# Selective state-space block plus feed-forward block with modulation gates

A Trainium2 kernel in raw Bass, and a series of changes to it. Each change is traced through the code, then its result is given.

The kernel walks B batches of NB blocks of 128 rows in a three-stage software pipeline. In each `part`, block `f` is projected, block `s` is scanned in eight units, and block `b` goes through the output and feed-forward stage. Each of the five engines runs its own program over the same sequence of `part` calls, and named semaphores, whose counts in `part` are computed from the block index, order the exchanges. Nine per-block buffers have two slots chosen by block parity, while `yx`, `state`, `xn` and the two dense PSUM banks are single and are reused under waits. The vector engine does the scans and the gating, the tensor engine the projections and state sums, the scalar engine the exponentials and affine steps, GpSimd the elementwise products, and the sync engine the DMAs.

## The inputs

The reference program's inputs, by name, type and shape:

~~~text
L0_attn_x: float32 [4, 4096, 512]
L0_attn_w_in: float32 [1024, 512]
L0_attn_b_in: float32 [1024]
L0_attn_w_dt: float32 [512, 512]
L0_attn_b_dt: float32 [512]
L0_attn_A_log: float32 [512, 16]
L0_attn_w_B: float32 [16, 512]
L0_attn_b_B: float32 [16]
L0_attn_w_C: float32 [16, 512]
L0_attn_b_C: float32 [16]
L0_attn_D: float32 [512]
L0_attn_w_out: float32 [512, 512]
L0_attn_b_out: float32 [512]
L0_attn_gamma: float32 [512]
L0_attn_beta: float32 [512]
L0_ffn_Win: float32 [512, 64]
L0_ffn_bin_: float32 [64]
L0_ffn_W1: float32 [64, 16]
L0_ffn_b1: float32 [64, 16]
L0_ffn_W2: float32 [64, 16]
L0_ffn_b2: float32 [64]
L0_ffn_Wout: float32 [64, 512]
L0_ffn_bout: float32 [512]
L0_c: float32 [4, 512]
L0_wmod: float32 [512, 3072]
~~~

## The kernel

This version passes the check below.

~~~python
def build_program(nc, ap, B, L, D, N, M, INNER):
    import concourse.bass as bass
    from concourse import mybir
    from contextlib import ExitStack
    f32 = mybir.dt.float32
    f32r = mybir.dt.float32r
    ALU = mybir.AluOpType
    ACT = mybir.ActivationFunctionType
    T = 128
    P = 128
    KD = D // P
    NB = L // T
    U = 64
    SU = T // U
    UNITS = KD * SU
    G = T // 32
    HN = N // 2
    J = INNER // 2
    EPS = 1e-5
    ctx = ExitStack()
    with ctx:
        def sb(name, shape, dt=f32):
            return ctx.enter_context(nc.sbuf_tensor(name, shape, dt))
        def pb(name, shape):
            return ctx.enter_context(nc.psum_tensor(name, shape, f32))
        def sem(name):
            return ctx.enter_context(nc.semaphore(name))
        w_in = sb("w_in_t", [P, KD, 2 * D])
        w_dt = sb("w_dt_t", [P, KD, D])
        w_out = sb("w_out_t", [P, KD, D])
        w_cb = sb("w_cb_t", [P, KD, 2 * N])
        win2 = sb("win2", [P, KD, 2 * M])
        ident = sb("ident", [P, P])
        mask = sb("mask", [P, 32])
        sel_c = sb("sel_c", [2 * 32, N, P], f32r)
        rows = sb("rows", [64 + 2 * N, D])
        ones = sb("ones", [64, P])
        sel_b_t = sb("sel_b", [64 + 2 * N, N])
        b_out, bout_g = rows[0:1, :], rows[32:33, :]
        b_rep = rows[64:64 + 2 * N, :].rearrange("p (g q t) -> p g q t", g=G, q=4)
        sel_b = sel_b_t[64:64 + 2 * N, :]
        b_in = sb("b_in_col", [P, 2 * KD])
        b_dt = sb("b_dt_col", [P, KD])
        d_skip = sb("d_skip_col", [P, KD])
        b_cb = sb("b_cb_col", [2 * N, 1])
        neg_a = sb("neg_a", [P, KD, N])
        w1 = sb("w1", [P, J])
        b1 = sb("b1", [P, J])
        w2 = sb("w2", [P, J])
        b2 = sb("b2", [P, 1])
        bin2 = sb("bin2", [P, 1])
        c_t = sb("c_t", [P, KD, B])
        c_tmp = sb("c_tmp", [P, KD, B])
        mod_all = sb("mod_all", [P, 4 * KD, B])
        mod = sb("mod", [P, 4 * KD])
        gain = sb("gain", [P, D])
        shift = sb("shift", [P, D])
        wout_g = sb("wout_g", [P, D])
        x_in = sb("x_in", [P, 2, D])
        x_res = sb("x_res", [P, 2, D])
        xn = sb("xn", [P, D])
        h_t = sb("h_t", [P, 2, KD, T])
        xs_t = sb("xs_t", [P, 2, KD, T])
        sz_t = sb("sz_t", [P, 2, KD, T])
        ez = ev = sb("ez", [P, KD, T])
        v_t = u_t = sb("v_t", [P, KD, T])
        dt_t = sb("dt_t", [P, 2, KD, T])
        u_hi = sb("u_hi", [P, D], f32r)
        u_lo = sb("u_lo", [P, D], f32r)
        u_st = sb("u_st", [P, 2, G, D], f32r)
        cb_t = sb("cb_t", [2 * N, T])
        c_st = sb("c_st", [2 * 32, T], f32r)
        b_st = sb("b_st", [P, G, N], f32r)
        b_dg = sb("b_dg", [P, 2, G, N, 32], f32r)
        c_bc = sb("c_bc", [P, 2, N, T])
        decay = sb("decay", [P, KD, SU, N, U])
        dec0 = sb("dec0", [P, SU, N])
        carry = sb("carry", [P, N])
        hs = sb("hs", [P, 4, N, U])
        state = sb("state", [P, KD, N])
        pr = sb("pr", [P, 2, N, T])
        yx = sb("yx", [P, T])
        xn2 = xn
        h2_t = sb("h2_t", [P, KD, T])
        rel = sb("rel", [P, J, T])
        t1 = rel[:, 0:D // T, :].rearrange("p a b -> p (a b)")
        gm = sb("gm", [P, T])
        st = [sb(f"st{n}", [P, 6]) for n in range(3)]
        mv = [sb(f"mv{n}", [P, 2]) for n in range(3)]
        lv = [sb(f"lv{n}", [P, 1]) for n in range(3)]
        rstd = [sb(f"rstd{n}", [P, 1]) for n in range(3)]
        eps = sb("eps", [P, 1])
        idle = sb("idle", [P, 1])
        work = decay[:, :, :, :, :].rearrange("p a b c d -> p (a b c d)")
        wm4 = work[:, 0:KD * 4 * D].rearrange("p (k n) -> p k n", k=KD)
        wmg = work[:, 0:KD * 2 * D].rearrange("p (k n) -> p k n", k=KD)
        row = lambda n: work[:, (2 * KD + n) * D:(2 * KD + n + 1) * D]
        gamma_b, beta_b, wout_b, bout_b, sign, gate_a, gate_b = (row(n) for n in range(7))
        c_rep = row(7).rearrange("p (k n) -> p k n", k=KD)
        b_ps = pb("b_ps", [P, 2, N * U])
        dn = [pb(f"dense{n}", [P, 512]) for n in range(2)]
        y_ps = [pb(f"y_ps{n}", [P, 512]) for n in range(2)]
        names = """w_loaded b2_loaded wm_loaded wmg_loaded rows_loaded x_loaded_even x_loaded_odd ust_loaded stored_even stored_odd
        const_zeroed const_masks sel_copied neg_done scal_done c_exp c_one c_rcp silu_c mods_ps mods_done
        c_rep_done gates_ps sign_done gate_done gates_done batch_ready
        st0_done mv0_done lv0_done rstd0_done xn_done xt_ps h_done xs_ps xs_done v_ps v_done ab_done ev_done
        lnv_done dt_done u_done u_ps uhi_done ulo_done z_ps z_done ez_done ez1_done ezr_done sz_done
        cb_ps cb_done chi_done clo_done brep_done bst_ps bhi_done blo_done bdg_done cbc_ps cbc_done xres_done
        dec_done dec0_done dec_zeroed carry_done b_ps_done b_fixed scan_done state_saved prod_done y_ps_done
        yx_done yz_done
        pre_ps st1_done mv1_done lv1_done rstd1_done t1_done tg_done x1_done st2_done mv2_done lv2_done
        rstd2_done xn2_done x2t_ps h2_done s_ps rel_done gm_done out_ps out_done""".split()
        S = {n: sem(n) for n in names}
        x_loaded = [S["x_loaded_even"], S["x_loaded_odd"]]
        stored = [S["stored_even"], S["stored_odd"]]
        Q = 16
        def x_count(k, p):
            return k * (Q // 2) + (Q - p * (Q // 2))
        N_WEIGHTS = 4 + 5 * 2 + 6
        N_UST = 4 * G
        blk = ctx.enter_context(nc.Block(no_gpsimd_drain=True))
        def batches(eng, start, part):
            with eng.Fori(0, B) as batch:
                start(batch)
                k = batch * NB
                part(k, None, None, 1)
                part(k + 1, k, None, 0)
                with eng.Fori(0, (NB - 2) // 2) as pair:
                    for m in (1, 2):
                        s = k + pair * 2 + m
                        part(s + 1, s, s - 1, m % 2)
                part(None, k + (NB - 1), k + (NB - 2), 1)
                part(None, None, k + (NB - 1), 0)
        @blk.sync
        def _(sp):
            def load(dst, src):
                sp.dma_start(dst, src).then_inc(S["w_loaded"], Q)
            load(w_in[:, :, :], ap["w_in_t"].rearrange("(k p) n -> p k n", p=P))
            load(w_dt[:, :, :], ap["w_dt_t"].rearrange("(k p) n -> p k n", p=P))
            load(w_out[:, :, :], ap["w_out_t"].rearrange("(k p) n -> p k n", p=P))
            load(w_cb[:, :, :], ap["w_cb_t"].rearrange("(k p) n -> p k n", p=P))
            for h in range(2):
                load(win2[:, :, h * M:(h + 1) * M], ap["Win"].rearrange("(k p) n -> p k n", p=P))
                load(bin2[h * M:(h + 1) * M, :], ap["bin"].rearrange("(p a) -> p a", a=1))
                for dst, src in ((w1, "W1"), (b1, "b1"), (w2, "W2")):
                    load(dst[h * M:(h + 1) * M, :], ap[src][:, h * J:(h + 1) * J])
            load(b_out, ap["b_out"].rearrange("(a n) -> a n", a=1))
            load(b_in[:, :], ap["b_in_c"])
            load(b_dt[:, :], ap["b_dt_c"])
            load(d_skip[:, :], ap["D_c"])
            load(b_cb[:, :], ap["b_cb"].rearrange("(p a) -> p a", a=1))
            load(neg_a[:, :, :], ap["A_log_c"])
            sp.dma_start(c_t[:, :, :], ap["c_t"]).then_inc(S["c_exp"], Q)
            sp.wait_ge(S["const_zeroed"], 6)
            sp.dma_start(b2[0:M, :], ap["b2"].rearrange("(p a) -> p a", a=1)).then_inc(S["b2_loaded"], Q)
            sp.wait_ge(S["sel_copied"], 1)
            for n, v in enumerate((0, 1, 3, 4)):
                sp.dma_start(wm4[:, :, n * D:(n + 1) * D],
                             ap["wmod"][:, v * D:(v + 1) * D].rearrange("(k p) n -> p k n", p=P)
                             ).then_inc(S["wm_loaded"], Q)
            sp.wait_ge(S["mods_ps"], 1)
            def load_x(k, p):
                sp.dma_start(x_in[:, p, :], ap["x"][bass.ds(k * T, T), :]).then_inc(x_loaded[p], Q)
            def start(batch):
                sp.wait_ge(S["out_done"], batch * NB)
                for n, v in enumerate((2, 5)):
                    sp.dma_start(wmg[:, :, n * D:(n + 1) * D],
                                 ap["wmod"][:, v * D:(v + 1) * D].rearrange("(k p) n -> p k n", p=P)
                                 ).then_inc(S["wmg_loaded"], Q)
                for dst, src in ((gamma_b, "gamma"), (beta_b, "beta"), (bout_b, "bout")):
                    sp.dma_start(dst, ap[src].rearrange("(a n) -> a n", a=1).to_broadcast([P, D])
                                 ).then_inc(S["rows_loaded"], Q)
                for h in range(2):
                    sp.dma_start(wout_b[h * M:(h + 1) * M, :], ap["Wout"]).then_inc(S["rows_loaded"], Q)
                load_x(batch * NB, 0)
                load_x(batch * NB + 1, 1)
            def part(f, s, b, p, more=True):
                q = 1 - p
                if s is not None and more:
                    sp.wait_ge(S["xn_done"], s + 1)
                    sp.wait_ge(S["xres_done"], s + 1)
                    load_x(s + 2, p)
                if f is not None:
                    sp.wait_ge(S["uhi_done"], f + 1)
                    sp.wait_ge(S["ulo_done"], f + 1)
                    for quad, src in enumerate((u_hi, u_hi, u_lo, u_lo)):
                        for g in range(G):
                            sp.dma_start(u_st[32 * quad:32 * quad + 32, q, g, :].bitcast(f32),
                                         src[32 * g:32 * g + 32, :].bitcast(f32)).then_inc(S["ust_loaded"], Q)
                if b is not None:
                    sp.wait_ge(S["out_done"], b + 1)
                    sp.dma_start(ap["out"][bass.ds(b * T, T), :], x_res[:, q, :]).then_inc(stored[q], Q)
            with sp.Fori(0, B) as batch:
                start(batch)
                k = batch * NB
                part(k, None, None, 1)
                part(k + 1, k, None, 0)
                with sp.Fori(0, (NB - 4) // 2) as pair:
                    for m in (1, 2):
                        s = k + pair * 2 + m
                        part(s + 1, s, s - 1, m % 2)
                part(k + (NB - 2), k + (NB - 3), k + (NB - 4), 1)
                part(k + (NB - 1), k + (NB - 2), k + (NB - 3), 0, more=False)
                part(None, k + (NB - 1), k + (NB - 2), 1, more=False)
                part(None, None, k + (NB - 1), 0)
            for n in range(2):
                sp.wait_ge(stored[n], Q * B * NB // 2)
        @blk.gpsimd
        def _(gp):
            f_sel = work[0:64, 0:N * P].rearrange("p (n c) -> p n c", n=N)
            for t, v in ((ident, 0.0), (mask, 0.0), (sel_b_t, 0.0), (ones, 1.0), (b2, 0.0)):
                gp.memset(t[:, :], v).then_inc(S["const_zeroed"], 1)
            gp.memset(f_sel, 0.0).then_inc(S["const_zeroed"], 1)
            gp.wait_ge(S["const_zeroed"], 6)
            def select(view, base, pattern, n):
                gp.affine_select(out=view, in_=view, compare_op=ALU.not_equal, fill=1.0, base=base,
                                 pattern=pattern, channel_multiplier=1).then_inc(S["const_masks"], 1)
                gp.wait_ge(S["const_masks"], n)
            select(ident[:, :], 0, [[-1, P]], 1)
            for q in range(4):
                select(mask[:, :], -32 * q, [[-1, 32]], 2 + q)
            select(sel_b, -N, [[-1, N]], 6)
            for q in range(2):
                select(f_sel, -32 * q, [[-1, N], [0, P]], 7 + q)
            def start(batch):
                gp.wait_ge(S["batch_ready"], batch + 1)
                for n in range(2):
                    gp.wait_ge(stored[n], batch * (NB * Q // 2))
            def part(f, s, b, p):
                q = 1 - p
                for u in range(UNITS):
                    j, half = u // SU, u % SU
                    if s is not None:
                        gp.wait_ge(S["scan_done"], s * UNITS + (u + 1))
                        if u == 0:
                            gp.wait_ge(S["cbc_done"], s * 4 + 4)
                        if half == 0 and (b is not None or j >= 2):
                            gp.wait_ge(S["y_ps_done"], s * KD + (j - 1))
                        gp.tensor_tensor(pr[:, j % 2, :, half * U:(half + 1) * U], hs[:, u % 4, :, :],
                                         c_bc[:, p, :, half * U:(half + 1) * U], ALU.mult
                                         ).then_inc(S["prod_done"], 1)
                    if u == 3 and b is not None:
                        gp.wait_ge(S["t1_done"], b + 1)
                        gp.tensor_tensor(t1[:, :], t1[:, :], gain[:, :], ALU.mult).then_inc(S["tg_done"], 1)
                        gp.wait_ge(S["tg_done"], b + 1)
                        gp.tensor_tensor(x_res[:, q, :], x_res[:, q, :], t1[:, :], ALU.add
                                         ).then_inc(S["x1_done"], 1)
                    if u == 5 and s is not None:
                        gp.wait_ge(x_loaded[p], x_count(s, p))
                        if b is not None:
                            gp.wait_ge(stored[p], s * (Q // 2) - p * (Q // 2))
                        gp.tensor_tensor(x_res[:, p, :], x_in[:, p, :], shift[:, :], ALU.add
                                         ).then_inc(S["xres_done"], 1)
                    if u == 6 and f is not None:
                        gp.wait_ge(S["dt_done"], f + 1)
                        gp.wait_ge(S["u_ps"], f)
                        gp.tensor_tensor(u_t[:, :, :], dt_t[:, q, :, :], xs_t[:, q, :, :], ALU.mult
                                         ).then_inc(S["u_done"], 1)
            batches(gp, start, part)
        @blk.tensor
        def _(pe):
            mm = nc.tensor.matmul
            pe.wait_ge(S["w_loaded"], Q * N_WEIGHTS)
            pe.wait_ge(S["const_masks"], 8)
            pe.wait_ge(S["silu_c"], 1)
            pe.wait_ge(S["wm_loaded"], Q * 4)
            for m in range(4 * KD):
                for j in range(KD):
                    last = mm(dn[0][:, m * B:(m + 1) * B], wm4[:, j, m * P:(m + 1) * P], c_t[:, j, :],
                              start=(j == 0), stop=(j == KD - 1))
            last.then_inc(S["mods_ps"], 1)
            pe.wait_ge(S["mods_done"], 2)
            def start(batch):
                pe.wait_ge(S["c_rep_done"], batch + 1)
                pe.wait_ge(S["wmg_loaded"], batch * (2 * Q) + 2 * Q)
                pe.wait_ge(S["out_done"], batch * NB)
                for n in range(2):
                    for j in range(KD):
                        last = mm(dn[n][:, :], c_rep[:, j, :], wmg[:, j, n * D:(n + 1) * D],
                                  start=(j == 0), stop=(j == KD - 1))
                last.then_inc(S["gates_ps"], 1)
                pe.wait_ge(S["batch_ready"], batch + 1)
            def scan_input(s, p, u, first):
                j, half = u // SU, u % SU
                if u == 0:
                    pe.wait_ge(S["bdg_done"], s + 1)
                    pe.wait_ge(S["ust_loaded"], s * (Q * N_UST) + Q * N_UST)
                if u >= 2 or not first:
                    pe.wait_ge(S["scan_done"], s * UNITS + (u - 1))
                for g in range(2):
                    for h in range(2):
                        bank = b_ps[:, u % 2, h * 512:(h + 1) * 512].rearrange("p (n t) -> p n t", t=U)
                        last = mm(bank[:, :, g * 32:(g + 1) * 32],
                                  u_st[:, p, 2 * half + g, j * P:(j + 1) * P],
                                  b_dg[:, p, 2 * half + g, h * HN:(h + 1) * HN, :], start=True, stop=True)
                last.then_inc(S["b_ps_done"], 1)
            def sum_states(s, j, first):
                pe.wait_ge(S["prod_done"], s * UNITS + SU * (j + 1))
                if j >= 2 or not first:
                    pe.wait_ge(S["yx_done"], s * KD + (j - 1))
                for n in range(N):
                    last = mm(y_ps[j % 2][:, 0:T], ident[:, :], pr[:, j % 2, n, :], start=(n == 0),
                              stop=(n == N - 1))
                last.then_inc(S["y_ps_done"], 1)
            def transpose4(dst, src, ready):
                for j in range(KD):
                    last = nc.tensor.transpose(dst[:, j * P:(j + 1) * P], src[:, j * P:(j + 1) * P], ident[:, :])
                last.then_inc(ready, 1)
            def project(dst, w, col, src, ready):
                for m in range(KD):
                    for j in range(KD):
                        last = mm(dst[:, m * T:(m + 1) * T], w[:, j, col + m * P:col + (m + 1) * P], src[:, j, :],
                                  start=(j == 0), stop=(j == KD - 1))
                last.then_inc(ready, 1)
            def part(f, s, b, p):
                q = 1 - p
                first = b is None
                if s is not None:
                    scan_input(s, p, 0, first)
                for u in range(UNITS):
                    if s is not None and u + 1 < UNITS:
                        scan_input(s, p, u + 1, first)
                    if u == 0 and b is not None:
                        sum_states(b, KD - 1, False)
                    if u in (3, 5, 7) and s is not None:
                        sum_states(s, (u - 3) // 2, first)
                    if u == 1 and f is not None:
                        if s is not None:
                            pe.wait_ge(S["cbc_done"], s * 4 + 4)
                        if b is not None:
                            pe.wait_ge(S["out_done"], b)
                        pe.wait_ge(S["xn_done"], f + 1)
                        transpose4(dn[1], xn, S["xt_ps"])
                    if u == 2 and b is not None:
                        if s is not None:
                            pe.wait_ge(S["z_done"], s + 1)
                        else:
                            pe.wait_ge(S["h2_done"], b * KD)
                        pe.wait_ge(S["yz_done"], b * KD + KD)
                        mm(dn[0][:, :], ones[0:1, :], b_out, start=True, stop=False)
                        for j in range(KD):
                            mm(dn[0][:, j * P:(j + 1) * P], h_t[:, q, j, :], ident[:, :], start=False, stop=False)
                        for j in range(KD):
                            last = mm(dn[0][:, :], sz_t[:, q, j, :], w_out[:, j, :], start=False,
                                      stop=(j == KD - 1))
                        last.then_inc(S["pre_ps"], 1)
                    if u == 3 and f is not None:
                        if b is not None:
                            pe.wait_ge(S["t1_done"], b + 1)
                        elif s is not None:
                            pe.wait_ge(S["z_done"], s + 1)
                        pe.wait_ge(S["h_done"], f * KD + KD)
                        project(dn[0], w_in, 0, h_t[:, q, :, :], S["xs_ps"])
                    if u == 4 and f is not None:
                        pe.wait_ge(S["xs_done"], f + 1)
                        project(dn[1], w_dt, 0, xs_t[:, q, :, :], S["v_ps"])
                    if u == 5 and f is not None:
                        pe.wait_ge(S["v_done"], f + 1)
                        for j in range(KD):
                            last = mm(dn[1][0:2 * N, 0:T], w_cb[:, j, :], xs_t[:, q, j, :], start=(j == 0),
                                      stop=(j == KD - 1))
                        last.then_inc(S["cb_ps"], 1)
                    if u == 5 and b is not None:
                        if f is not None:
                            pe.wait_ge(S["xs_done"], f + 1)
                        pe.wait_ge(S["t1_done"], b + 1)
                        pe.wait_ge(S["xn2_done"], b + 1)
                        transpose4(dn[0], xn2, S["x2t_ps"])
                    if u == 6 and f is not None:
                        pe.wait_ge(S["brep_done"], f + 1)
                        for g in range(G):
                            last = mm(dn[1][:, T + g * N:T + (g + 1) * N],
                                      b_rep[:, g, :, :].rearrange("p a b -> p (a b)"), sel_b,
                                      start=True, stop=True)
                        last.then_inc(S["bst_ps"], 1)
                        pe.wait_ge(S["clo_done"], f + 1)
                        pe.wait_ge(S["blo_done"], f * 2 + 2)
                        for c in range(4):
                            if c == 1:
                                if b is not None:
                                    pe.wait_ge(S["h2_done"], b * KD + KD)
                                else:
                                    pe.wait_ge(S["xs_done"], f + 1)
                            if c >= 2:
                                pe.wait_ge(S["cbc_done"], f * 4 + (c - 1))
                            for n in range(4):
                                last = mm(dn[(c + 1) % 2][:, n * T:(n + 1) * T], sel_c[:, 4 * c + n, :], c_st[:, :],
                                          start=True, stop=True)
                            last.then_inc(S["cbc_ps"], 1)
                    if u == 6 and b is not None:
                        if f is not None:
                            pe.wait_ge(S["cbc_done"], f * 4 + 3)
                        else:
                            pe.wait_ge(S["out_done"], b)
                        pe.wait_ge(S["h2_done"], b * KD + KD)
                        for j in range(KD):
                            last = mm(dn[1][:, 0:T], win2[:, j, :], h2_t[:, j, :], start=(j == 0),
                                      stop=(j == KD - 1))
                        last.then_inc(S["s_ps"], 1)
                    if u == 7 and f is not None:
                        pe.wait_ge(S["cbc_done"], f * 4 + 4)
                        pe.wait_ge(S["u_done"], f + 1)
                        transpose4(dn[0], u_t[:, :, :].rearrange("p a b -> p (a b)"), S["u_ps"])
                        pe.wait_ge(S["ulo_done"], f + 1)
                        project(dn[0], w_in, D, h_t[:, q, :, :], S["z_ps"])
                    if u == 7 and b is not None:
                        pe.wait_ge(S["gm_done"], b * J + J)
                        mm(dn[1][:, :], gm[:, :], wout_g[:, :], start=True, stop=False)
                        mm(dn[1][:, :], ones[32:33, :], bout_g, start=False, stop=True).then_inc(S["out_ps"], 1)
            batches(pe, start, part)
        @blk.scalar
        def _(act):
            A = nc.scalar.activation
            nc.scalar.preload_act_table_set("natural_log_exp_and_others")
            act.wait_ge(S["w_loaded"], Q * N_WEIGHTS)
            A(neg_a[:, :, :], neg_a[:, :, :], ACT.Exp).then_inc(S["neg_done"], 1)
            act.wait_ge(S["c_exp"], Q)
            A(c_tmp[:, :, :], c_t[:, :, :], ACT.Exp, scale=-1.0).then_inc(S["c_exp"], 1)
            def start(batch):
                act.wait_ge(S["scal_done"], 1)
                act.wait_ge(S["batch_ready"], batch + 1)
            def decays(k, p, j, h, first):
                if h == 0:
                    if j == 0:
                        act.wait_ge(S["dt_done"], k + 1)
                    if not first:
                        act.wait_ge(S["scan_done"], k * UNITS + (SU * (j + 1) - UNITS))
                for n in range(h * HN, (h + 1) * HN):
                    last = A(decay[:, j, :, n, :], dt_t[:, p, j, :].rearrange("p (s t) -> p s t", s=SU), ACT.Exp,
                             scale=neg_a[:, j, n:n + 1])
                last.then_inc(S["dec_done"], 1)
            def inv_std(n, k):
                act.wait_ge(S[f"mv{n}_done"], k + 1)
                A(lv[n][:, :], mv[n][:, 1:2], ACT.Ln, bias=eps[:, :]).then_inc(S[f"lv{n}_done"], 1)
                act.wait_ge(S[f"lv{n}_done"], k + 1)
                A(rstd[n][:, :], lv[n][:, :], ACT.Exp, scale=-0.5).then_inc(S[f"rstd{n}_done"], 1)
            def modulate(dst, psum, done, scale, shift_):
                for j in range(KD):
                    A(dst[:, j, :], psum[:, j * T:(j + 1) * T], ACT.Identity, scale=mod[:, scale + j:scale + j + 1],
                      bias=mod[:, shift_ + j:shift_ + j + 1]).then_inc(done, 1)
            def part(f, s, b, p):
                q = 1 - p
                first = b is None
                for u in range(UNITS):
                    if u == 0 and f is not None:
                        inv_std(0, f)
                    if u < UNITS - SU and s is not None:
                        decays(s, p, u // SU + 1, u % SU, first)
                    if u >= UNITS - SU and f is not None:
                        decays(f, q, 0, u % SU, s is None)
                    if u == 2 and f is not None:
                        act.wait_ge(S["xt_ps"], f + 1)
                        if b is not None:
                            act.wait_ge(S["pre_ps"], b + 1)
                        modulate(h_t[:, q, :, :], dn[1], S["h_done"], KD, 0)
                    if u == 2 and b is not None:
                        inv_std(1, b)
                    if u == 4 and b is not None:
                        inv_std(2, b)
                    if u == 5 and f is not None:
                        act.wait_ge(S["v_done"], f + 1)
                        act.wait_ge(S["sz_done"], f)
                        A(ev[:, :, :], v_t[:, :, :], ACT.Abs).then_inc(S["ab_done"], 1)
                        act.wait_ge(S["ab_done"], f + 1)
                        A(ev[:, :, :], ev[:, :, :], ACT.Exp, scale=-1.0).then_inc(S["ev_done"], 1)
                        act.wait_ge(S["ev_done"], f + 1)
                        A(ev[:, :, :], ev[:, :, :], ACT.Ln, bias=1.0).then_inc(S["lnv_done"], 1)
                        act.wait_ge(S["cb_ps"], f + 1)
                        act.wait_ge(S["brep_done"], f)
                        A(cb_t[:, :], dn[1][0:2 * N, 0:T], ACT.Identity, bias=b_cb[:, :]).then_inc(S["cb_done"], 1)
                    if u == 5 and b is not None:
                        act.wait_ge(S["x2t_ps"], b + 1)
                        act.wait_ge(S["s_ps"], b)
                        modulate(h2_t, dn[0], S["h2_done"], 3 * KD, 2 * KD)
                    if u == 6 and f is not None:
                        if b is not None:
                            act.wait_ge(S["prod_done"], b * UNITS + UNITS)
                        for c in range(4):
                            act.wait_ge(S["cbc_ps"], f * 4 + (c + 1))
                            A(c_bc[:, q, 4 * c:4 * c + 4, :], dn[(c + 1) % 2][:, :].rearrange("p (n t) -> p n t", n=4),
                              ACT.Copy).then_inc(S["cbc_done"], 1)
                    if u == 6 and b is not None:
                        act.wait_ge(S["s_ps"], b + 1)
                        act.wait_ge(S["gm_done"], b * J)
                        for j in range(J):
                            A(rel[:, j, :], dn[1][:, 0:T], ACT.Relu, scale=w1[:, j:j + 1], bias=b1[:, j:j + 1]
                              ).then_inc(S["rel_done"], 1)
                    if u == 7 and f is not None:
                        act.wait_ge(S["u_ps"], f + 1)
                        act.wait_ge(S["ust_loaded"], f * (Q * N_UST))
                        A(u_hi[:, :], dn[0][:, :], ACT.Copy).then_inc(S["uhi_done"], 1)
                        act.wait_ge(S["z_done"], f + 1)
                        act.wait_ge(S["dt_done"], f + 1)
                        A(ez[:, :, :], sz_t[:, q, :, :], ACT.Exp, scale=-1.0).then_inc(S["ez_done"], 1)
            batches(act, start, part)
        @blk.vector
        def _(dve):
            V = nc.vector
            def inc(ins, name, v):
                ins.then_inc(S[name], 1)
                dve.wait_ge(S[name], v)
            dve.wait_ge(S["const_masks"], 8)
            V.tensor_copy(sel_c[:, :, :], work[0:64, 0:N * P].rearrange("p (n c) -> p n c", n=N)
                          ).then_inc(S["sel_copied"], 1)
            V.memset(eps[:, :], EPS)
            dve.wait_ge(S["c_exp"], Q + 1)
            V.tensor_scalar(c_tmp[:, :, :], c_tmp[:, :, :], 1.0, None, ALU.add).then_inc(S["c_one"], 1)
            dve.wait_ge(S["c_one"], 1)
            V.reciprocal(c_tmp[:, :, :], c_tmp[:, :, :]).then_inc(S["c_rcp"], 1)
            dve.wait_ge(S["c_rcp"], 1)
            V.tensor_tensor(c_t[:, :, :], c_t[:, :, :], c_tmp[:, :, :], ALU.mult).then_inc(S["silu_c"], 1)
            dve.wait_ge(S["neg_done"], 1)
            V.tensor_scalar(neg_a[:, :, :], neg_a[:, :, :], -1.0, None, ALU.mult)
            dve.wait_ge(S["w_loaded"], Q * N_WEIGHTS)
            dve.wait_ge(S["b2_loaded"], Q)
            V.scalar_tensor_tensor(b1[:, :], w1[:, :], bin2[:, :], b1[:, :], ALU.mult, ALU.add
                                   ).then_inc(S["scal_done"], 1)
            dve.wait_ge(S["mods_ps"], 1)
            for n, plus in enumerate((0.0, 1.0, 0.0, 1.0)):
                last = V.tensor_scalar(mod_all[:, n * KD:(n + 1) * KD, :],
                                       dn[0][:, n * KD * B:(n + 1) * KD * B].rearrange("p (m b) -> p m b", b=B),
                                       plus, None, ALU.add)
            last.then_inc(S["mods_done"], 2)
            def start(batch):
                dve.wait_ge(S["mods_done"], 2)
                dve.wait_ge(S["silu_c"], 1)
                V.tensor_copy(c_rep[:, :, :], c_t[:, :, bass.ds(batch, 1)].to_broadcast([P, KD, P])
                              ).then_inc(S["c_rep_done"], 1)
                V.tensor_copy(mod[:, :], mod_all[:, :, bass.ds(batch, 1)].rearrange("p m b -> p (m b)"))
                V.memset(state[:, :, :], 0.0)
                dve.wait_ge(S["rows_loaded"], batch * (5 * Q) + 5 * Q)
                dve.wait_ge(S["gates_ps"], batch + 1)
                for n, gate in enumerate((gate_a, gate_b)):
                    V.tensor_scalar(sign, dn[n][:, :], 0.0, 2.0, ALU.is_ge, ALU.mult).then_inc(S["sign_done"], 1)
                    dve.wait_ge(S["sign_done"], batch * 6 + (3 * n + 1))
                    V.tensor_scalar(sign, sign, -1.0, None, ALU.add).then_inc(S["sign_done"], 1)
                    dve.wait_ge(S["sign_done"], batch * 6 + (3 * n + 2))
                    V.tensor_tensor(gate, sign, dn[n][:, :], ALU.mult).then_inc(S["sign_done"], 1)
                    dve.wait_ge(S["sign_done"], batch * 6 + (3 * n + 3))
                    V.scalar_tensor_tensor(gate, gate, 0.25, sign, ALU.max, ALU.mult).then_inc(S["gate_done"], 1)
                    dve.wait_ge(S["gate_done"], batch * 2 + (n + 1))
                V.tensor_tensor(gain[:, :], gate_a, gamma_b, ALU.mult)
                V.tensor_tensor(shift[:, :], gate_a, beta_b, ALU.mult)
                V.tensor_tensor(wout_g[:, :], gate_b, wout_b, ALU.mult)
                V.tensor_tensor(bout_g, gate_b[32:33, :], bout_b[32:33, :], ALU.mult
                                ).then_inc(S["batch_ready"], 1)
                dve.wait_ge(S["batch_ready"], batch + 1)
            def scan_unit(s, p, u, first):
                j, half = u // SU, u % SU
                if half == 0:
                    dve.wait_ge(S["dec_done"], s * (2 * KD) + (2 * j + 2))
                    V.tensor_copy(dec0[:, :, :], decay[:, j, :, :, 0]).then_inc(S["dec0_done"], 1)
                    dve.wait_ge(S["dec0_done"], s * KD + (j + 1))
                    V.memset(decay[:, j, :, :, 0], 0.0).then_inc(S["dec_zeroed"], 1)
                    if not first:
                        dve.wait_ge(S["state_saved"], s * KD + (j + 1 - KD))
                    before = state[:, j, :]
                else:
                    before = hs[:, (u - 1) % 4, :, U - 1]
                    dve.wait_ge(S["scan_done"], s * UNITS + u)
                V.tensor_tensor(carry[:, :], dec0[:, half, :], before, ALU.mult).then_inc(S["carry_done"], 1)
                dve.wait_ge(S["carry_done"], s * UNITS + (u + 1))
                dve.wait_ge(S["b_ps_done"], s * UNITS + (u + 1))
                inputs = b_ps[:, u % 2, :]
                heads = inputs.rearrange("p (n t) -> p n t", t=U)[:, :, 0]
                V.tensor_tensor(heads, heads, carry[:, :], ALU.add).then_inc(S["b_fixed"], 1)
                dve.wait_ge(S["b_fixed"], s * UNITS + (u + 1))
                dve.wait_ge(S["dec_zeroed"], s * KD + (j + 1))
                if u >= 4 or not first:
                    dve.wait_ge(S["prod_done"], s * UNITS + (u - 3))
                V.tensor_tensor_scan(hs[:, u % 4, :, :].rearrange("p n t -> p (n t)"),
                                     decay[:, j, half, :, :].rearrange("p n t -> p (n t)"), inputs, 0.0,
                                     ALU.mult, ALU.add).then_inc(S["scan_done"], 1)
                if half == SU - 1:
                    dve.wait_ge(S["scan_done"], s * UNITS + (u + 1))
                    V.tensor_copy(state[:, j, :], hs[:, u % 4, :, U - 1]).then_inc(S["state_saved"], 1)
            def gate_y(s, p, j):
                dve.wait_ge(S["yz_done"], s * KD + j)
                dve.wait_ge(S["y_ps_done"], s * KD + (j + 1))
                V.scalar_tensor_tensor(yx[:, :], xs_t[:, p, j, :], d_skip[:, j:j + 1], y_ps[j % 2][:, 0:T],
                                       ALU.mult, ALU.add).then_inc(S["yx_done"], 1)
                dve.wait_ge(S["yx_done"], s * KD + (j + 1))
                V.tensor_tensor(sz_t[:, p, j, :], sz_t[:, p, j, :], yx[:, :], ALU.mult).then_inc(S["yz_done"], 1)
            def moments(n, k, src):
                V.bn_stats(st[n][:, :], src).then_inc(S[f"st{n}_done"], 1)
                dve.wait_ge(S[f"st{n}_done"], k + 1)
                V.memset(idle[:, :], 0.0)
                V.bn_aggr(mv[n][:, :], st[n][:, :]).then_inc(S[f"mv{n}_done"], 1)
            def normalize(n, k, dst, src, done):
                dve.wait_ge(S[f"rstd{n}_done"], k + 1)
                V.tensor_scalar(dst, src, mv[n][:, 0:1], rstd[n][:, :], ALU.subtract, ALU.mult).then_inc(done, 1)
            def bias4(dst, psum, bias, done):
                V.tensor_tensor(dst, psum[:, :].rearrange("p (k t) -> p k t", k=KD),
                                bias.unsqueeze(2).to_broadcast([P, KD, T]), ALU.add).then_inc(done, 1)
            def part(f, s, b, p):
                q = 1 - p
                first = b is None
                for u in range(UNITS):
                    if u == 0 and f is not None:
                        dve.wait_ge(x_loaded[q], x_count(f, q))
                        dve.wait_ge(S["xn_done"], f)
                        moments(0, f, x_in[:, q, :])
                    if u == 0 and s is not None:
                        dve.wait_ge(S["ez_done"], s + 1)
                        V.tensor_scalar(ez[:, :, :], ez[:, :, :], 1.0, None, ALU.add).then_inc(S["ez1_done"], 1)
                        dve.wait_ge(S["ez1_done"], s + 1)
                        V.reciprocal(ez[:, :, :], ez[:, :, :]).then_inc(S["ezr_done"], 1)
                        dve.wait_ge(S["ezr_done"], s + 1)
                        V.tensor_tensor(sz_t[:, p, :, :], sz_t[:, p, :, :], ez[:, :, :], ALU.mult
                                        ).then_inc(S["sz_done"], 1)
                        dve.wait_ge(S["sz_done"], s + 1)
                    if u == 1 and b is not None:
                        gate_y(b, q, KD - 1)
                    if u == 1 and f is not None:
                        dve.wait_ge(S["xt_ps"], f)
                        if b is not None:
                            dve.wait_ge(S["x2t_ps"], b)
                        normalize(0, f, xn[:, :], x_in[:, q, :], S["xn_done"])
                    if u == 3 and b is not None:
                        dve.wait_ge(S["gm_done"], b * J)
                        normalize(1, b, t1[:, :], dn[0][:, :], S["t1_done"])
                    if u == 4 and f is not None:
                        dve.wait_ge(S["xs_ps"], f + 1)
                        bias4(xs_t[:, q, :, :], dn[0], b_in[:, 0:KD], S["xs_done"])
                    if u == 4 and s is not None:
                        gate_y(s, p, 0)
                    if u == 5 and b is not None:
                        if f is not None:
                            dve.wait_ge(S["xt_ps"], f + 1)
                        normalize(2, b, xn2[:, :], x_res[:, q, :], S["xn2_done"])
                    if u == 5 and f is not None:
                        dve.wait_ge(S["v_ps"], f + 1)
                        dve.wait_ge(S["u_ps"], f)
                        bias4(v_t[:, :, :], dn[1], b_dt[:, :], S["v_done"])
                    if u == 6 and s is not None:
                        gate_y(s, p, 1)
                    if u == 6 and f is not None:
                        dve.wait_ge(S["cb_done"], f + 1)
                        dve.wait_ge(S["cbc_ps"], f * 4)
                        V.tensor_copy(c_st[0:32, :], cb_t[:, :]).then_inc(S["chi_done"], 1)
                        dve.wait_ge(S["chi_done"], f + 1)
                        V.tensor_tensor(c_st[32:64, :], cb_t[:, :], c_st[0:32, :].bitcast(f32), ALU.subtract
                                        ).then_inc(S["clo_done"], 1)
                        dve.wait_ge(S["bst_ps"], f)
                        V.tensor_copy(b_rep,
                                      cb_t[:, :].rearrange("p (g o t) -> p g o t", g=G, o=1
                                                           ).to_broadcast([2 * N, G, 4, 32])
                                      ).then_inc(S["brep_done"], 1)
                    if s is not None:
                        scan_unit(s, p, u, first)
                    if u == 2 and b is not None:
                        dve.wait_ge(S["pre_ps"], b + 1)
                        moments(1, b, dn[0][:, :])
                    if u == 4 and b is not None:
                        dve.wait_ge(S["x1_done"], b + 1)
                        moments(2, b, x_res[:, q, :])
                    if u == 5 and f is not None:
                        dve.wait_ge(S["lnv_done"], f + 1)
                        V.scalar_tensor_tensor(dt_t[:, q, :, :].rearrange("p k t -> p (k t)"),
                                               v_t[:, :, :].rearrange("p k t -> p (k t)"), 0.0,
                                               ev[:, :, :].rearrange("p k t -> p (k t)"), ALU.max, ALU.add
                                               ).then_inc(S["dt_done"], 1)
                    if u == 6 and f is not None:
                        dve.wait_ge(S["bst_ps"], f + 1)
                        dve.wait_ge(S["bdg_done"], f)
                        src = dn[1][:, T:T + G * N].rearrange("p (g n) -> p g n", g=G)
                        V.tensor_copy(b_st[:, :, :], src).then_inc(S["bhi_done"], 1)
                        dve.wait_ge(S["bhi_done"], f + 1)
                        for quad in (1, 3):
                            rows = slice(32 * quad, 32 * quad + 32)
                            V.tensor_tensor(b_st[rows, :, :], src[rows], b_st[rows, :, :].bitcast(f32),
                                            ALU.subtract).then_inc(S["blo_done"], 1)
                        dve.wait_ge(S["blo_done"], f * 2 + 2)
                        for g in range(G):
                            last = V.tensor_tensor(
                                b_dg[:, q, g, :, :], mask[:, :].unsqueeze(1).to_broadcast([P, N, 32]),
                                b_st[:, g, :].bitcast(f32).unsqueeze(2).to_broadcast([P, N, 32]), ALU.mult)
                        last.then_inc(S["bdg_done"], 1)
                    if u == 7 and b is not None:
                        dve.wait_ge(S["rel_done"], b * J + J)
                        dve.wait_ge(S["out_ps"], b)
                        V.tensor_scalar(gm[:, :], rel[:, 0, :], w2[:, 0:1], b2[:, :], ALU.mult, ALU.add
                                        ).then_inc(S["gm_done"], 1)
                        for j in range(1, J):
                            dve.wait_ge(S["gm_done"], b * J + j)
                            V.scalar_tensor_tensor(gm[:, :], rel[:, j, :], w2[:, j:j + 1], gm[:, :], ALU.mult,
                                                   ALU.add).then_inc(S["gm_done"], 1)
                    if u == 7 and f is not None:
                        dve.wait_ge(S["uhi_done"], f + 1)
                        V.tensor_tensor(u_lo[:, :], dn[0][:, :], u_hi[:, :].bitcast(f32), ALU.subtract
                                        ).then_inc(S["ulo_done"], 1)
                        dve.wait_ge(S["z_ps"], f + 1)
                        bias4(sz_t[:, q, :, :], dn[0], b_in[:, KD:2 * KD], S["z_done"])
                    if u == 7 and b is not None:
                        dve.wait_ge(S["out_ps"], b + 1)
                        V.tensor_tensor(x_res[:, q, :], x_res[:, q, :], dn[1][:, :], ALU.add
                                        ).then_inc(S["out_done"], 1)
                    if u == 7 and s is not None:
                        gate_y(s, p, 2)
            batches(dve, start, part)
def kernel(L0_attn_x, L0_attn_w_in, L0_attn_b_in, L0_attn_w_dt, L0_attn_b_dt, L0_attn_A_log, L0_attn_w_B,
           L0_attn_b_B, L0_attn_w_C, L0_attn_b_C, L0_attn_D, L0_attn_w_out, L0_attn_b_out, L0_attn_gamma,
           L0_attn_beta, L0_ffn_Win, L0_ffn_bin_, L0_ffn_W1, L0_ffn_b1, L0_ffn_W2, L0_ffn_b2, L0_ffn_Wout,
           L0_ffn_bout, L0_c, L0_wmod):
    import numpy as np
    import concourse.bacc as bacc
    from concourse import mybir
    from concourse.bass_utils import run_bass_kernel_spmd
    B, L, D = L0_attn_x.shape
    N = L0_attn_A_log.shape[1]
    M, INNER = L0_ffn_W1.shape
    P = 128
    a = np.asarray
    columns = lambda v: a(v).reshape(-1, P).T
    arrays = {
        "x": a(L0_attn_x).reshape(B * L, D),
        "w_in_t": a(L0_attn_w_in).T, "w_dt_t": a(L0_attn_w_dt).T, "w_out_t": a(L0_attn_w_out).T,
        "w_cb_t": np.concatenate([a(L0_attn_w_C), a(L0_attn_w_B)]).T,
        "b_cb": np.concatenate([a(L0_attn_b_C), a(L0_attn_b_B)]),
        "b_in_c": columns(L0_attn_b_in), "b_dt_c": columns(L0_attn_b_dt), "D_c": columns(L0_attn_D),
        "A_log_c": a(L0_attn_A_log).reshape(-1, P, N).transpose(1, 0, 2),
        "b_out": L0_attn_b_out, "gamma": L0_attn_gamma, "beta": L0_attn_beta,
        "Win": L0_ffn_Win, "bin": L0_ffn_bin_, "W1": L0_ffn_W1, "b1": L0_ffn_b1, "W2": L0_ffn_W2,
        "b2": L0_ffn_b2, "Wout": L0_ffn_Wout, "bout": L0_ffn_bout,
        "c_t": a(L0_c).T.reshape(-1, P, B).transpose(1, 0, 2), "wmod": L0_wmod,
    }
    arrays = {n: np.ascontiguousarray(v) for n, v in arrays.items()}
    nc = bacc.Bacc("TRN2", target_bir_lowering=False, num_devices=1)
    ap = {n: nc.dram_tensor(f"in_{n}", v.shape, mybir.dt.from_np(v.dtype), kind="ExternalInput").ap()
          for n, v in arrays.items()}
    ap["out"] = nc.dram_tensor("out_dram", (B * L, D), mybir.dt.float32, kind="ExternalOutput").ap()
    build_program(nc, ap, B, L, D, N, M, INNER)
    r = run_bass_kernel_spmd(nc, [{f"in_{n}": v for n, v in arrays.items()}], core_ids=[0])
    return r.results[0]["out_dram"].reshape(B, L, D)
~~~

## The check

Each version is built for the chip and then run in the instruction-level simulator with its race detector on. The run must end, and the outputs must be finite and agree with the reference within bounds. A version can fail by a data race (a PSUM bank conflict among them), a semaphore race, a deadlock, NaN or inf, wrong values, a read of memory that it has not written, or a refusal by the build. The simulator fills memory that was never written with NaN and refuses most reads of bytes that still belong to an earlier tile.

## Change 1, to the kernel above

~~~diff
--- before.py
+++ after.py
@@ -90,7 +90,6 @@
         lv = [sb(f"lv{n}", [P, 1]) for n in range(3)]
         rstd = [sb(f"rstd{n}", [P, 1]) for n in range(3)]
         eps = sb("eps", [P, 1])
-        idle = sb("idle", [P, 1])
         work = decay[:, :, :, :, :].rearrange("p a b c d -> p (a b c d)")
         wm4 = work[:, 0:KD * 4 * D].rearrange("p (k n) -> p k n", k=KD)
         wmg = work[:, 0:KD * 2 * D].rearrange("p (k n) -> p k n", k=KD)
@@ -100,7 +99,7 @@
         b_ps = pb("b_ps", [P, 2, N * U])
         dn = [pb(f"dense{n}", [P, 512]) for n in range(2)]
         y_ps = [pb(f"y_ps{n}", [P, 512]) for n in range(2)]
-        names = """w_loaded b2_loaded wm_loaded wmg_loaded rows_loaded x_loaded_even x_loaded_odd ust_loaded stored_even stored_odd
+        names = """w_loaded b2_loaded wm_loaded wmg_loaded rows_loaded x_loaded ust_loaded stored
         const_zeroed const_masks sel_copied neg_done scal_done c_exp c_one c_rcp silu_c mods_ps mods_done
         c_rep_done gates_ps sign_done gate_done gates_done batch_ready
         st0_done mv0_done lv0_done rstd0_done xn_done xt_ps h_done xs_ps xs_done v_ps v_done ab_done ev_done
@@ -111,11 +110,7 @@
         pre_ps st1_done mv1_done lv1_done rstd1_done t1_done tg_done x1_done st2_done mv2_done lv2_done
         rstd2_done xn2_done x2t_ps h2_done s_ps rel_done gm_done out_ps out_done""".split()
         S = {n: sem(n) for n in names}
-        x_loaded = [S["x_loaded_even"], S["x_loaded_odd"]]
-        stored = [S["stored_even"], S["stored_odd"]]
         Q = 16
-        def x_count(k, p):
-            return k * (Q // 2) + (Q - p * (Q // 2))
         N_WEIGHTS = 4 + 5 * 2 + 6
         N_UST = 4 * G
         blk = ctx.enter_context(nc.Block(no_gpsimd_drain=True))
@@ -160,7 +155,7 @@
                              ).then_inc(S["wm_loaded"], Q)
             sp.wait_ge(S["mods_ps"], 1)
             def load_x(k, p):
-                sp.dma_start(x_in[:, p, :], ap["x"][bass.ds(k * T, T), :]).then_inc(x_loaded[p], Q)
+                sp.dma_start(x_in[:, p, :], ap["x"][bass.ds(k * T, T), :]).then_inc(S["x_loaded"], Q)
             def start(batch):
                 sp.wait_ge(S["out_done"], batch * NB)
                 for n, v in enumerate((2, 5)):
@@ -189,7 +184,7 @@
                                          src[32 * g:32 * g + 32, :].bitcast(f32)).then_inc(S["ust_loaded"], Q)
                 if b is not None:
                     sp.wait_ge(S["out_done"], b + 1)
-                    sp.dma_start(ap["out"][bass.ds(b * T, T), :], x_res[:, q, :]).then_inc(stored[q], Q)
+                    sp.dma_start(ap["out"][bass.ds(b * T, T), :], x_res[:, q, :]).then_inc(S["stored"], Q)
             with sp.Fori(0, B) as batch:
                 start(batch)
                 k = batch * NB
@@ -203,8 +198,7 @@
                 part(k + (NB - 1), k + (NB - 2), k + (NB - 3), 0, more=False)
                 part(None, k + (NB - 1), k + (NB - 2), 1, more=False)
                 part(None, None, k + (NB - 1), 0)
-            for n in range(2):
-                sp.wait_ge(stored[n], Q * B * NB // 2)
+            sp.wait_ge(S["stored"], Q * B * NB)
         @blk.gpsimd
         def _(gp):
             f_sel = work[0:64, 0:N * P].rearrange("p (n c) -> p n c", n=N)
@@ -224,8 +218,7 @@
                 select(f_sel, -32 * q, [[-1, N], [0, P]], 7 + q)
             def start(batch):
                 gp.wait_ge(S["batch_ready"], batch + 1)
-                for n in range(2):
-                    gp.wait_ge(stored[n], batch * (NB * Q // 2))
+                gp.wait_ge(S["stored"], batch * (NB * Q))
             def part(f, s, b, p):
                 q = 1 - p
                 for u in range(UNITS):
@@ -246,9 +239,9 @@
                         gp.tensor_tensor(x_res[:, q, :], x_res[:, q, :], t1[:, :], ALU.add
                                          ).then_inc(S["x1_done"], 1)
                     if u == 5 and s is not None:
-                        gp.wait_ge(x_loaded[p], x_count(s, p))
+                        gp.wait_ge(S["x_loaded"], s * Q + Q)
                         if b is not None:
-                            gp.wait_ge(stored[p], s * (Q // 2) - p * (Q // 2))
+                            gp.wait_ge(S["stored"], s * Q - Q)
                         gp.tensor_tensor(x_res[:, p, :], x_in[:, p, :], shift[:, :], ALU.add
                                          ).then_inc(S["xres_done"], 1)
                     if u == 6 and f is not None:
@@ -411,7 +404,6 @@
         @blk.scalar
         def _(act):
             A = nc.scalar.activation
-            nc.scalar.preload_act_table_set("natural_log_exp_and_others")
             act.wait_ge(S["w_loaded"], Q * N_WEIGHTS)
             A(neg_a[:, :, :], neg_a[:, :, :], ACT.Exp).then_inc(S["neg_done"], 1)
             act.wait_ge(S["c_exp"], Q)
@@ -575,7 +567,6 @@
                     dve.wait_ge(S["scan_done"], s * UNITS + (u + 1))
                     V.tensor_copy(state[:, j, :], hs[:, u % 4, :, U - 1]).then_inc(S["state_saved"], 1)
             def gate_y(s, p, j):
-                dve.wait_ge(S["yz_done"], s * KD + j)
                 dve.wait_ge(S["y_ps_done"], s * KD + (j + 1))
                 V.scalar_tensor_tensor(yx[:, :], xs_t[:, p, j, :], d_skip[:, j:j + 1], y_ps[j % 2][:, 0:T],
                                        ALU.mult, ALU.add).then_inc(S["yx_done"], 1)
@@ -584,7 +575,7 @@
             def moments(n, k, src):
                 V.bn_stats(st[n][:, :], src).then_inc(S[f"st{n}_done"], 1)
                 dve.wait_ge(S[f"st{n}_done"], k + 1)
-                V.memset(idle[:, :], 0.0)
+                dve.wait_ge(S["const_masks"], 8)
                 V.bn_aggr(mv[n][:, :], st[n][:, :]).then_inc(S[f"mv{n}_done"], 1)
             def normalize(n, k, dst, src, done):
                 dve.wait_ge(S[f"rstd{n}_done"], k + 1)
@@ -597,7 +588,7 @@
                 first = b is None
                 for u in range(UNITS):
                     if u == 0 and f is not None:
-                        dve.wait_ge(x_loaded[q], x_count(f, q))
+                        dve.wait_ge(S["x_loaded"], f * Q + Q)
                         dve.wait_ge(S["xn_done"], f)
                         moments(0, f, x_in[:, q, :])
                     if u == 0 and s is not None:
~~~

The change merges the even and odd `x_loaded` and `stored` semaphores into one each, drops the table preload and the `yz_done` wait in `gate_y`, and puts a `const_masks` wait in place of the `idle` memset. Two things are to be checked: whether `x_loaded` at `f * Q + Q` means that block `f` has landed in `x_in`, and whether `yx` is rewritten only after its last reader finishes.

In `start` the sync engine issues `load_x(batch * NB, 0)` and `load_x(batch * NB + 1, 1)` with no wait between them, and both add 16 to `S["x_loaded"]`. Each fills 128 partitions, so each is spread over 16 DMA engines. The DMA page of the Trainium skill states that each engine posts its own +1 when its data lands, and that two DMAs in flight on one semaphore fill each other's count. For block 0 the vector engine waits for `f * Q + Q` = 16. Ten increments from the first load and six from the second meet it, while rows of `x_in[:, 0, :]` that `bn_stats` reads are still missing.

`yx` holds a second fault. At a batch's end `gate_y` with `j` = 2 is followed directly by `j` = 3, and the `y_ps_done` wait between them does not cover the earlier multiply's read. It is met later, since `gate_y` first runs in the second `part`, after block 0's wait. A count of 16 does not identify which load has landed.

Verdict: it fails with a semaphore race.

Result: the version failed with a semaphore race.

~~~text
SemaphoreRace: DVE (I-2634) waits for semaphore $105 x_loaded >= 16, which can be met by SP (I-102) (incremented it to 16) and also by SP (I-111) (incremented it to 32): on hardware the wait may pass after either.
~~~

## Change 2, to the kernel above

~~~diff
--- before.py
+++ after.py
@@ -90,7 +90,6 @@
         lv = [sb(f"lv{n}", [P, 1]) for n in range(3)]
         rstd = [sb(f"rstd{n}", [P, 1]) for n in range(3)]
         eps = sb("eps", [P, 1])
-        idle = sb("idle", [P, 1])
         work = decay[:, :, :, :, :].rearrange("p a b c d -> p (a b c d)")
         wm4 = work[:, 0:KD * 4 * D].rearrange("p (k n) -> p k n", k=KD)
         wmg = work[:, 0:KD * 2 * D].rearrange("p (k n) -> p k n", k=KD)
@@ -583,8 +582,8 @@
                 V.tensor_tensor(sz_t[:, p, j, :], sz_t[:, p, j, :], yx[:, :], ALU.mult).then_inc(S["yz_done"], 1)
             def moments(n, k, src):
                 V.bn_stats(st[n][:, :], src).then_inc(S[f"st{n}_done"], 1)
+                dve.wait_ge(S["const_masks"], 8)
                 dve.wait_ge(S[f"st{n}_done"], k + 1)
-                V.memset(idle[:, :], 0.0)
                 V.bn_aggr(mv[n][:, :], st[n][:, :]).then_inc(S[f"mv{n}_done"], 1)
             def normalize(n, k, dst, src, done):
                 dve.wait_ge(S[f"rstd{n}_done"], k + 1)
~~~

The change removes the `idle` buffer and its memset from `moments`, and puts a wait for `const_masks` at 8 ahead of the existing `st{n}_done` wait. Two things are to be checked: whether `bn_aggr` reads `st[n]` only after the write by `bn_stats` is complete, and whether `const_masks` reaches 8 without depending on anything that the vector engine does after this wait.

In `moments`, `bn_stats` writes `st[n]` and carries `.then_inc(S[f"st{n}_done"], 1)`. It runs once per block for each `n`, and no other instruction increments that semaphore. Before call `k` the count is `k`, so `dve.wait_ge(S[f"st{n}_done"], k + 1)` can be met only by the completion of this very `bn_stats`. That wait is now the last line before `bn_aggr`, so the read of `st[n]` follows the write. The removed memset wrote only `idle`, which nothing read.

`const_masks` is incremented by `select` alone: once for `ident`, four times for `mask`, once for `sel_b` and twice for `f_sel`, eight in all. The GpSimd program runs these before its block loop. They need only its own six `const_zeroed` increments and its own earlier `const_masks` counts, so nothing in the chain waits for the vector engine. The vector program's first wait is already for the same 8, and the count never falls. Inside the loops the added wait is therefore already satisfied on every trip.

Verdict: it passes the check.

Result: the version passed the check.

## Change 3, to the kernel above

~~~diff
--- before.py
+++ after.py
@@ -574,13 +574,14 @@
                 if half == SU - 1:
                     dve.wait_ge(S["scan_done"], s * UNITS + (u + 1))
                     V.tensor_copy(state[:, j, :], hs[:, u % 4, :, U - 1]).then_inc(S["state_saved"], 1)
+                    dve.wait_ge(S["state_saved"], s * KD + (j + 1))
             def gate_y(s, p, j):
-                dve.wait_ge(S["yz_done"], s * KD + j)
                 dve.wait_ge(S["y_ps_done"], s * KD + (j + 1))
                 V.scalar_tensor_tensor(yx[:, :], xs_t[:, p, j, :], d_skip[:, j:j + 1], y_ps[j % 2][:, 0:T],
                                        ALU.mult, ALU.add).then_inc(S["yx_done"], 1)
                 dve.wait_ge(S["yx_done"], s * KD + (j + 1))
                 V.tensor_tensor(sz_t[:, p, j, :], sz_t[:, p, j, :], yx[:, :], ALU.mult).then_inc(S["yz_done"], 1)
+                dve.wait_ge(S["yz_done"], s * KD + (j + 1))
             def moments(n, k, src):
                 V.bn_stats(st[n][:, :], src).then_inc(S[f"st{n}_done"], 1)
                 dve.wait_ge(S[f"st{n}_done"], k + 1)
~~~

The change adds a `state_saved` wait after the copy into `state` in `scan_unit`, and moves the `yz_done` wait of `gate_y` from its start to its end with the count raised by one. Two things are to be checked: whether both new counts are reached by instructions already issued when the waits run, and whether every write of `yx` follows completion of the preceding multiply that reads it.

The copy into `state[:, j, :]` runs once for each `j` of a block, at `half == SU - 1`, so four times a block with KD = 4. For block `s` and chunk `j` it raises `state_saved` from `s * KD + j` to `s * KD + (j + 1)`, the count awaited on the next line. The copy is already issued there, and its own `scan_done` wait names a scan issued earlier. In `gate_y`, the multiply into `sz_t` is likewise issued before the new last line, and calls come in the order `j` = 0, 1, 2 in one `part` and `j` = 3 in the next, before the following block's `j` = 0. That multiply brings `yz_done` to exactly `s * KD + (j + 1)`. Neither wait needs another engine to act after it.

The only writer of `yx` is the `scalar_tensor_tensor` in `gate_y`, and its reader is the multiply that follows. Each call now returns only when that multiply has completed, so the next call's write of `yx` comes after the read. The first call has no earlier reader.

Verdict: it passes the check.

Result: the version passed the check.

## Change 4, on top of change 2

~~~diff
--- before.py
+++ after.py
@@ -90,6 +90,7 @@
         lv = [sb(f"lv{n}", [P, 1]) for n in range(3)]
         rstd = [sb(f"rstd{n}", [P, 1]) for n in range(3)]
         eps = sb("eps", [P, 1])
+        idle = sb("idle", [P, 1])
         work = decay[:, :, :, :, :].rearrange("p a b c d -> p (a b c d)")
         wm4 = work[:, 0:KD * 4 * D].rearrange("p (k n) -> p k n", k=KD)
         wmg = work[:, 0:KD * 2 * D].rearrange("p (k n) -> p k n", k=KD)
@@ -574,7 +575,6 @@
                     dve.wait_ge(S["scan_done"], s * UNITS + (u + 1))
                     V.tensor_copy(state[:, j, :], hs[:, u % 4, :, U - 1]).then_inc(S["state_saved"], 1)
             def gate_y(s, p, j):
-                dve.wait_ge(S["yz_done"], s * KD + j)
                 dve.wait_ge(S["y_ps_done"], s * KD + (j + 1))
                 V.scalar_tensor_tensor(yx[:, :], xs_t[:, p, j, :], d_skip[:, j:j + 1], y_ps[j % 2][:, 0:T],
                                        ALU.mult, ALU.add).then_inc(S["yx_done"], 1)
~~~

The change declares the `idle` buffer again, without any instruction that uses it, and removes the `yz_done` wait at the start of `gate_y`. Two things are to be checked: whether `yz_done` at `b * KD + KD` still tells the tensor engine that all of `sz_t` for that block is written, and whether the multiply that reads `yx` is complete before the next call writes `yx`.

Each `gate_y` call still ends in a multiply into `sz_t[:, p, j, :]` with `.then_inc(S["yz_done"], 1)`, four per block in the order `j` = 0 to 3. The tensor engine waits for `b * KD + KD`, which block `b`'s fourth multiply reaches, before it uses `sz_t` with `w_out`. That place holds, and the declared `idle` is touched by no instruction.

`yx` is one `[P, T]` buffer. In `part(None, k + (NB - 1), k + (NB - 2), 1)` the last vector statement is `gate_y(s, p, 2)`, whose multiply reads `yx`. The next part, `part(None, None, k + (NB - 1), 0)`, has `f` and `s` both None, so unit 0 issues nothing and unit 1 goes straight to `gate_y(b, q, KD - 1)`. Its only wait before writing `yx` is `y_ps_done` at `b * KD + 4`. The tensor engine posts that after `prod_done` at `b * 8 + 8` and `yx_done` at `b * 4 + 2`, neither of which needs the `j` = 2 multiply. The vector engine's own last `yx_done` wait, `b * 4 + 3`, names the instruction before that multiply. The write of `yx` is unordered against that read.

Verdict: it fails with a data race.

Result: the version failed with a data race.

~~~text
RaceCondition: Single-core race (core 0)
WRITE(yx) without proper synchronization with prior op READ(yx) which is DVE instruction #2569, but this WRITE is only synchronized with DVE instructions through #2568.
Prior Instruction I-3592 : DVE TensorTensor wait:S[yx_done]>=R[DVE_tmp_3485] out=[dt.float32@sz_t_set+768:[[1024, 128], [1, 128]]] in=[dt.float32@sz_t_set+768:[[1024, 128], [1, 128]], dt.float32@yx_set:[[128, 128], [1, 128]]] op=AluOpType.mult  update:S[yz_done]++1
[cut]
~~~

## Change 5, to the kernel above

~~~diff
--- before.py
+++ after.py
@@ -552,8 +552,6 @@
                     V.tensor_copy(dec0[:, :, :], decay[:, j, :, :, 0]).then_inc(S["dec0_done"], 1)
                     dve.wait_ge(S["dec0_done"], s * KD + (j + 1))
                     V.memset(decay[:, j, :, :, 0], 0.0).then_inc(S["dec_zeroed"], 1)
-                    if not first:
-                        dve.wait_ge(S["state_saved"], s * KD + (j + 1 - KD))
                     before = state[:, j, :]
                 else:
                     before = hs[:, (u - 1) % 4, :, U - 1]
~~~

The change removes the `state_saved` wait that `scan_unit` makes, except in a batch's first block, before it reads `state[:, j, :]` for the carry. Two things are to be checked: whether the preceding block's copy into `state[:, j, :]` is complete, under some remaining wait, when the `carry` multiply reads it, and whether each later copy into `state[:, j, :]` follows that read.

`state[:, j, :]` is read for the carry only at `half == 0`. In that branch the vector engine first copies `decay` into `dec0` and then executes `dve.wait_ge(S["dec0_done"], s * KD + (j + 1))`, a count that only this unit's `dec0` copy reaches. The preceding block's copy into `state[:, j, :]` was issued at its unit `2 * j + 1`, before this `dec0` copy on the same queue. The Trainium skill's PSUM and VectorE pages state that the vector queue is strict FIFO and that an intervening vector operation, or a semaphore, removes the stale read. Both stand between that copy and the `carry` multiply, so the saved value is read.

The multiply that reads `state[:, j, :]` at unit `2 * j` increments `carry_done`, and the next line waits for `s * UNITS + (u + 1)`, so the read is complete within that unit. The next copy into the same slice comes at unit `2 * j + 1`, behind a `scan_done` wait at `s * UNITS + (u + 1)`. The overwrite follows the read. `state_saved` is still incremented, but no wait depends on it.

Verdict: it passes the check.

Result: the version passed the check.

## Change 6, to the kernel above

~~~diff
--- before.py
+++ after.py
@@ -411,7 +411,6 @@
         @blk.scalar
         def _(act):
             A = nc.scalar.activation
-            nc.scalar.preload_act_table_set("natural_log_exp_and_others")
             act.wait_ge(S["w_loaded"], Q * N_WEIGHTS)
             A(neg_a[:, :, :], neg_a[:, :, :], ACT.Exp).then_inc(S["neg_done"], 1)
             act.wait_ge(S["c_exp"], Q)
~~~

The change removes the call that preloads the activation table set `natural_log_exp_and_others` at the start of the scalar engine's program. Two things are to be checked: whether a table set that holds `Exp` is active before the first activation on `neg_a`, and whether each later `Ln`, `Exp`, `Abs`, `Identity`, `Relu` and `Copy` inside the `Fori` loops runs with a set that holds it.

The first activation is `A(neg_a[:, :, :], neg_a[:, :, :], ACT.Exp)`, after the `w_loaded` wait. The removed call carried no `.then_inc`, so no count in the program included it. The Trainium skill's ScalarE pages state that a pass of the compiler back end puts a table load before every activation that needs one. The `Exp` on `neg_a` therefore gets a set that holds it without an explicit preload.

Inside the loops, `decays`, `inv_std` and the `ev` and `ez` lines use `Exp`, `inv_std` and the `lnv_done` line use `Ln`, and the rest are `Abs`, `Identity`, `Relu` and `Copy`. The same pages place the last four in every set, and list `natural_log_exp_and_others` as holding both `exp` and `ln`. A load is put before every activation that needs one, in a loop body too. A switch costs about 2.66 µs and alters no operand. Every hand-over from this engine is a `then_inc` on an activation, and all of those lines and their waits are unchanged, so values and order stay the same.

Verdict: it passes the check.

Result: the version passed the check.

## Change 7, on top of change 6

~~~diff
--- before.py
+++ after.py
@@ -574,7 +574,6 @@
                     dve.wait_ge(S["scan_done"], s * UNITS + (u + 1))
                     V.tensor_copy(state[:, j, :], hs[:, u % 4, :, U - 1]).then_inc(S["state_saved"], 1)
             def gate_y(s, p, j):
-                dve.wait_ge(S["yz_done"], s * KD + j)
                 dve.wait_ge(S["y_ps_done"], s * KD + (j + 1))
                 V.scalar_tensor_tensor(yx[:, :], xs_t[:, p, j, :], d_skip[:, j:j + 1], y_ps[j % 2][:, 0:T],
                                        ALU.mult, ALU.add).then_inc(S["yx_done"], 1)
~~~

The change removes the `yz_done` wait at the start of `gate_y`, so that the function begins with its `y_ps_done` wait. Two things are to be checked: whether the write of `yx` is ordered after the preceding call's multiply into `sz_t` has read `yx`, and whether `yx_done` still releases each `y_ps` bank to the tensor engine only after that bank has been read.

`yx` is a single `[P, T]` buffer: `gate_y` writes it with `scalar_tensor_tensor`, then reads it in the multiply into `sz_t`. At a batch's end, `part(None, k + (NB - 1), k + (NB - 2), 1)` closes with `gate_y(s, p, 2)`. The following `part(None, None, k + (NB - 1), 0)` gives the vector engine nothing at unit 0, and unit 1 begins with `gate_y(b, q, KD - 1)`. Between the `j` = 2 multiply and the `j` = 3 write only `y_ps_done` at `b * KD + 4` is awaited. `sum_states` posts it on `prod_done` at `b * 8 + 8` and `yx_done` at `b * 4 + 2`; the multiply increments neither, and its own `yz_done` is no longer awaited here.

For the banks, `sum_states` with `j` waits for `yx_done` at `s * KD + (j - 1)`, except for `j` below 2 in a batch's first block, which comes behind the `batch_ready` wait. That count is reached by the `yx` write two chunks earlier, which is the last reader of `y_ps[j % 2]`; for `j` = 0 it is the preceding block's chunk 2. These lines are unchanged and the place holds. The `j` = 3 write of `yx` remains unordered against the `j` = 2 read.

Verdict: it fails with a data race.

Result: the version failed with a data race.

~~~text
RaceCondition: Single-core race (core 0)
WRITE(yx) without proper synchronization with prior op READ(yx) which is DVE instruction #2663, but this WRITE is only synchronized with DVE instructions through #2662.
Prior Instruction I-3591 : DVE TensorTensor wait:S[yx_done]>=R[DVE_tmp_3484] out=[dt.float32@sz_t_set+768:[[1024, 128], [1, 128]]] in=[dt.float32@sz_t_set+768:[[1024, 128], [1, 128]], dt.float32@yx_set:[[128, 128], [1, 128]]] op=AluOpType.mult  update:S[yz_done]++1
[cut]
~~~
